# A change to a kernel

A Trainium2 kernel in Tile for eight cores. Each change is traced through the code before it is run; then its result is given, and at the end why.

## The inputs

From the reference program:

~~~python
kernel_name = 'mk_sandwich_d1_jaxref_r8_72153a'
~~~

The reference program's inputs, by name, type and shape, before any split over the cores:

~~~text
L0_attn_x: bfloat16 [2, 2048, 128]
L0_attn_wq: bfloat16 [128, 1024]
L0_attn_wk_down: bfloat16 [128, 64]
L0_attn_wv_down: bfloat16 [128, 64]
L0_attn_wk_up: bfloat16 [32, 128]
L0_attn_wv_up: bfloat16 [32, 128]
L0_attn_wo: bfloat16 [1024, 128]
L0_ffn_w1_w: bfloat16 [512, 128]
L0_ffn_w1_s: bfloat16 [512]
L0_ffn_w2_w: bfloat16 [512, 128]
L0_ffn_w2_s: bfloat16 [512]
L0_ffn_h1_w: bfloat16 [512, 512]
L0_ffn_h1_s: bfloat16 [512]
L0_ffn_h2_w: bfloat16 [512, 512]
L0_ffn_h2_s: bfloat16 [512]
L0_ffn_w3_w: bfloat16 [128, 512]
L0_ffn_w3_s: bfloat16 [128]
~~~

## The kernel

This version passes the check below.

~~~python
import numpy as np
import concourse.bass as bass
import concourse.tile as tile
from concourse import mybir
from concourse.libnrt import PhysicalAddress, get_dma_mask_from_physical, logical_to_physical_core_id
ACT = mybir.ActivationFunctionType
ALU = mybir.AluOpType
F32 = mybir.dt.float32
BF16 = mybir.dt.bfloat16
EPS = 1e-5
SCALE = 128.0 ** -0.5
def _mask(src, dst):
    return 0xFFFF if src == dst else get_dma_mask_from_physical(src, dst)
def _phys(arm, r):
    return logical_to_physical_core_id(arm.logical - arm.logical % 8 + r, arm.node_id_4)
def root_of(arm):
    dst = _phys(arm, 0)
    return PhysicalAddress.from_phys(dst, node_id=arm.node_id_4), _mask(_phys(arm, arm.logical % 8), dst)
def total_inc(arm):
    return sum(_mask(_phys(arm, r), _phys(arm, 0)).bit_count() for r in range(8))
def input_shard_spec():
    return {"L0_attn_x": ("core_a", None, None)}
def kernel(tc, ins, outs):
    nc = tc.nc
    V, S, G, PE = nc.vector, nc.scalar, nc.gpsimd, nc.tensor
    out = outs[0]
    x = ins["L0_attn_x"]
    cidx = V.snap(V.partition_id() % 4, min_val=0, max_val=3)
    import contextlib
    st = contextlib.ExitStack()
    with st:
        cp = st.enter_context(tc.sbuf_pool(name="const", bufs=1))
        wk = st.enter_context(tc.sbuf_pool(name="work", bufs=2))
        pp = st.enter_context(tc.sbuf_pool(name="probs", bufs=4))
        ps_s = st.enter_context(tc.psum_pool(name="ps_s", bufs=2))
        ps_v = st.enter_context(tc.psum_pool(name="ps_v", bufs=1))
        ps_m = st.enter_context(tc.psum_pool(name="ps_m", bufs=3))
        def const(shape, dt, name):
            return cp.tile(shape, dt, name=name)
        def misc(shape, dt):
            return ps_m.tile(shape, dt, name="misc", tag="misc")
        x_sb = [const([128, 4, 128], BF16, f"x{j}") for j in range(4)]
        xv = x[0].rearrange("(j p c) d -> j p c d", j=4, p=128)
        wq_sb = const([128, 1024], BF16, "wq")
        wkd = const([128, 64], BF16, "wkd")
        wvd = const([128, 64], BF16, "wvd")
        wku = const([32, 128], BF16, "wku")
        wvu = const([32, 128], BF16, "wvu")
        wo_sb = const([128, 8, 128], BF16, "wo")
        nc.sync.dma_start(out=x_sb[0][:], in_=xv[0])
        nc.scalar.dma_start(out=wku[:], in_=ins["L0_attn_wk_up"][:, :])
        nc.scalar.dma_start(out=wq_sb[:], in_=ins["L0_attn_wq"][:, :])
        nc.sync.dma_start(out=wkd[:], in_=ins["L0_attn_wk_down"][:, :])
        nc.sync.dma_start(out=x_sb[1][:], in_=xv[1])
        nc.scalar.dma_start(out=wvd[:], in_=ins["L0_attn_wv_down"][:, :])
        nc.sync.dma_start(out=x_sb[2][:], in_=xv[2])
        nc.sync.dma_start(out=x_sb[3][:], in_=xv[3])
        nc.sync.dma_start(out=wvu[:], in_=ins["L0_attn_wv_up"][:, :])
        nc.sync.dma_start(out=wo_sb[:], in_=ins["L0_attn_wo"].rearrange("(h e) d -> e h d", e=128))
        wn, sc = {}, {}
        for n in ("w1", "w2", "h1", "h2"):
            src = ins[f"L0_ffn_{n}_w"]
            w = const([128, 4, src.shape[1]], BF16, f"{n}n")
            nc.sync.dma_start(out=w[:], in_=src.rearrange("(p t) i -> p t i", t=4))
            s = const([128, 4], BF16, f"{n}s")
            nc.sync.dma_start(out=s[:], in_=ins[f"L0_ffn_{n}_s"].rearrange("(p t) -> p t", t=4))
            wn[n], sc[n] = w, s
        w3n = const([128, 512], BF16, "w3n")
        nc.sync.dma_start(out=w3n[:], in_=ins["L0_ffn_w3_w"][:, :])
        s3 = const([128, 1], BF16, "s3")
        nc.sync.dma_start(out=s3[:], in_=ins["L0_ffn_w3_s"].rearrange("(p t) -> p t", t=1))
        ident = const([128, 128], BF16, "ident")
        V.memset(ident[:], 1.0)
        G.affine_select(out=ident[:], in_=ident[:], compare_op=ALU.is_equal, fill=0.0,
                        base=0, pattern=[[-1, 128]], channel_multiplier=1)
        nhalf = const([128, 4], F32, "nhalf")
        V.memset(nhalf[:], -0.5)
        epst = const([128, 1], F32, "epst")
        V.memset(epst[:], EPS)
        wk4 = const([128, 2, 2, 32], BF16, "wk4")
        V.memset(wk4[:], 0.0)
        wqk = const([128, 4, 2, 2, 32], BF16, "wqk")
        V.memset(wqk[:], 0.0)
        warm = const([128, 2], F32, "warm")
        S.activation(warm[:, 0:1], epst[:], ACT.Sqrt)
        KT = [const([128, 512], BF16, f"KT{j}") for j in range(4)]
        QT = [const([128, 4, 128], BF16, f"QT{j}") for j in range(4)]
        VL = [const([128, 4, 2, 33], BF16, f"VL{j}") for j in range(4)]
        for j in range(4):
            V.memset(VL[j][:, :, :, 32:33], 1.0)
        dg = [[const([128, 2, 4, 128], BF16, f"dg{a}{t}") for t in range(4)] for a in range(2)]
        for t in range(1, 4):
            V.memset(dg[0][t][:, :, :, 0:32 * t], 0.0)
        mask4 = const([128, 4, 32], BF16, "mask4")
        V.memset(mask4[:], 1.0)
        mask = const([128, 32], BF16, "mask")
        gat = const([128, 4, 8, 128], BF16, "gat")
        res = const([128, 4, 128], BF16, "res")
        def late_consts():
            for cp_ in range(4):
                blk = mask4[32 * cp_:32 * cp_ + 32]
                G.affine_select(out=blk, in_=blk, compare_op=ALU.is_ge, fill=0.0,
                                base=-cp_, pattern=[[1, 4], [4, 32]], channel_multiplier=-4)
            V.tensor_copy(mask[:], mask4[:, bass.ds(cidx, 1), :].rearrange("p o q -> p (o q)"))
        def late_memsets():
            for t in range(1, 4):
                G.memset(dg[1][t][:, :, :, 0:32 * t], 0.0)
        def gat_memset(j):
            G.memset(gat[:, j], 0.0)
        wkuT = const([128, 32], BF16, "wkuT")
        wqT = const([128, 8, 128], BF16, "wqT")
        def prep_wqk():
            V.tensor_copy(wk4[:, :, 0, :], wkd[:].rearrange("p (g l) -> p g l", g=2))
            t = misc([128, 512], BF16)
            PE.transpose(t[:, 0:32], wku[:], ident[0:32, 0:32])
            S.copy(wkuT[:], t[:, 0:32])
            for hh in range(2):
                t = misc([128, 4, 128], BF16)
                for h in range(4):
                    PE.transpose(t[:, h, :], wq_sb[:, (4 * hh + h) * 128:(4 * hh + h + 1) * 128], ident[:])
                S.copy(wqT[:, 4 * hh:4 * hh + 4, :], t[:])
            t = misc([128, 2, 4, 32], F32)
            for h in range(8):
                PE.matmul(t[:, h // 4, h % 4, :], lhsT=wqT[:, h, :], rhs=wkuT[:], start=True, stop=True)
            S.copy(wqk[:, :, :, 0, :], t[:].rearrange("p g r l -> p r g l"))
        wvuT = const([128, 32], BF16, "wvuT")
        wvo = const([128, 2, 128], BF16, "wvo")
        def prep_wvo():
            t = misc([128, 512], BF16)
            PE.transpose(t[:, 0:32], wvu[:], ident[0:32, 0:32])
            V.tensor_copy(wvuT[:], t[:, 0:32])
            yield
            t = misc([128, 2, 128], F32)
            for h in range(8):
                g, r = h // 4, h % 4
                PE.matmul(t[32 * r:32 * r + 32, g, :], lhsT=wvuT[:], rhs=wo_sb[:, h, :], start=True, stop=True)
            m = wk.tile([128, 2], F32, name="wvom")
            V.tensor_reduce(m[:], t[:], axis=mybir.AxisListType.X, op=ALU.add)
            V.tensor_scalar(m[:], m[:], -1.0 / 128, None, op0=ALU.mult)
            for g in range(2):
                V.tensor_scalar(wvo[:, g, :], t[:, g, :], m[:, g:g + 1], None, op0=ALU.add)
            yield
        wT = {n: const([128, 4, 128], BF16, f"{n}T") for n in ("w1", "w2", "w3")}
        for n in ("h1", "h2"):
            wT[n] = const([128, 4, 4, 128], BF16, f"{n}T")
        def prep_ffn(n):
            if n == "w3":
                dgm = const([128, 128], BF16, "dg_w3")
                G.tensor_tensor(dgm[:], ident[:], s3[:].to_broadcast([128, 128]), op=ALU.mult)
                cen = const([128, 128], BF16, "cen_w3")
                G.memset(cen[:], -1.0 / 128)
                G.tensor_tensor(cen[:], cen[:], s3[:].to_broadcast([128, 128]), op=ALU.mult)
                yield
                t = misc([128, 4, 128], F32)
                wv = w3n[:].rearrange("d (p t) -> d t p", t=4)
                for ti in range(4):
                    PE.matmul(t[:, ti, :], lhsT=wv[:, ti, :], rhs=dgm[:], start=True, stop=False)
                    PE.matmul(t[:, ti, :], lhsT=wv[:, ti, :], rhs=cen[:], start=False, stop=True)
                V.tensor_copy(wT[n][:], t[:])
                yield
                return
            dgm = const([128, 4, 128], BF16, f"dg_{n}")
            if n == "w2":
                s = const([128, 4], BF16, "w2sh")
                G.tensor_scalar(s[:], sc[n][:], 0.5, None, op0=ALU.mult)
            else:
                s = sc[n]
            for t in range(4):
                G.tensor_tensor(dgm[:, t, :], ident[:], s[:, t:t + 1].to_broadcast([128, 128]), op=ALU.mult)
            yield
            if n in ("w1", "w2"):
                t = misc([128, 4, 128], F32)
                for to in range(4):
                    PE.matmul(t[:, to, :], lhsT=wn[n][:, to, :], rhs=dgm[:, to, :], start=True, stop=True)
                V.tensor_copy(wT[n][:], t[:])
                yield
            else:
                for ti in range(4):
                    t = misc([128, 4, 128], F32)
                    for to in range(4):
                        wv = wn[n][:, to, :].rearrange("o (p t) -> o t p", t=4)
                        PE.matmul(t[:, to, :], lhsT=wv[:, ti, :], rhs=dgm[:, to, :], start=True, stop=True)
                    V.tensor_copy(wT[n][:, ti], t[:])
                    yield
        def rstd_of(var_ap, n, nm):
            r = wk.tile([128, n], F32, name=f"r_{nm}")
            e = wk.tile([128, n], F32, name=f"e_{nm}")
            V.tensor_scalar(e[:], var_ap, EPS, None, op0=ALU.add)
            G.tensor_tensor(r[:], e[:], nhalf[:, 0:n], op=ALU.pow)
            return r
        def prep_chunk(j):
            head = j == 0
            stt = wk.tile([128, 4, 6], F32, name="stt")
            mv = wk.tile([128, 4, 2], F32, name="mv")
            xn = wk.tile([128, 4, 128], BF16, name="xn")
            for c in range(4):
                V.bn_stats(stt[:, c, :], x_sb[j][:, c, :])
            for c in range(4):
                V.bn_aggr(mv[:, c, :], stt[:, c, :])
            if head:
                r = wk.tile([128, 4], F32, name="r_ln0")
                S.activation(r[:], mv[:, :, 1], ACT.Sqrt, bias=epst[:, 0:1])
                S.activation(warm[:, 1:2], epst[:], ACT.Exp)
                V.reciprocal(r[:], r[:])
            else:
                r = rstd_of(mv[:, :, 1], 4, "ln0")
            yield
            tp = misc([128, 4, 128], BF16)
            for c in range(4):
                V.tensor_scalar(xn[:, c, :], x_sb[j][:, c, :], mv[:, c, 0:1], r[:, c:c + 1],
                                op0=ALU.subtract, op1=ALU.mult)
                PE.transpose(tp[:, c, :], xn[:, c, :], ident[:])
            xnT = wk.tile([128, 4, 4, 32], BF16, name="xnT")
            xqT = wk.tile([128, 128], BF16, name="xqT")
            V.tensor_copy(xqT[:], tp[:, bass.ds(cidx, 1), :].rearrange("p o q -> p (o q)"))
            if head:
                S.copy(xnT[:], tp[:].rearrange("d c (t p) -> d t c p", t=4))
            else:
                V.tensor_copy(xnT[:], tp[:].rearrange("d c (t p) -> d t c p", t=4))
            yield
            qp = misc([128, 4, 128], F32)
            for r_ in range(4):
                PE.matmul(qp[:, r_, :], lhsT=wqk[:, r_].rearrange("p a b l -> p (a b l)"), rhs=xqT[:],
                          start=True, stop=True)
            V.tensor_copy(QT[j][:], qp[:])
            yield
            kp = misc([128, 512], F32)
            PE.matmul(kp[:], lhsT=wk4[:].rearrange("p a b l -> p (a b l)"),
                      rhs=xnT[:].rearrange("d t c p -> d (t c p)"), start=True, stop=True)
            if head:
                S.copy(KT[j][:], kp[:])
            else:
                V.tensor_copy(KT[j][:], kp[:])
            yield
            vp = misc([128, 4, 2, 32], F32)
            for t in range(4):
                PE.matmul(vp[:, t].rearrange("k g l -> k (g l)"), lhsT=xnT[:, t].rearrange("d c p -> d (c p)"),
                          rhs=wvd[:], start=True, stop=True)
            V.tensor_copy(VL[j][:, :, :, 0:32], vp[:])
            yield
        x2s = [const([128, 128], F32, f"x2_{j}") for j in range(4)]
        xfT = [const([128, 128], BF16, f"xfT{j}") for j in range(4)]
        def post(j):
            on = ons[j]
            tp = misc([128, 2, 128], BF16)
            for g in range(2):
                PE.transpose(tp[:, g, :], on[:, 4 * g:4 * g + 4, :].rearrange("q r l -> q (r l)"), ident[:])
            onT = wk.tile([128, 2, 128], BF16, name="onT")
            V.tensor_copy(onT[:], tp[:])
            yield
            ap_ = misc([128, 128], F32)
            for g in range(2):
                PE.matmul(ap_[:], lhsT=onT[:, g, :], rhs=wvo[:, g, :], start=(g == 0), stop=(g == 1))
            s6 = wk.tile([128, 6], F32, name="s6")
            mv = wk.tile([128, 2], F32, name="mv1")
            V.bn_stats(s6[:], ap_[:])
            V.bn_aggr(mv[:], s6[:])
            r = rstd_of(mv[:, 1:2], 1, "ln1")
            V.scalar_tensor_tensor(x2s[j][:], ap_[:], r[:, 0:1],
                                   x_sb[j][:, bass.ds(cidx, 1), :].rearrange("p o d -> p (o d)"),
                                   op0=ALU.mult, op1=ALU.add)
            yield
            s6 = wk.tile([128, 6], F32, name="s6")
            mv = wk.tile([128, 2], F32, name="mv2")
            V.bn_stats(s6[:], x2s[j][:])
            V.bn_aggr(mv[:], s6[:])
            r = rstd_of(mv[:, 1:2], 1, "ln2")
            yield
            xf = wk.tile([128, 128], BF16, name="xf")
            V.tensor_scalar(xf[:], x2s[j][:], mv[:, 0:1], r[:, 0:1], op0=ALU.subtract, op1=ALU.mult)
            tp = misc([128, 128], BF16)
            PE.transpose(tp[:], xf[:], ident[:])
            V.tensor_copy(xfT[j][:], tp[:])
            yield
        hA = [const([128, 4, 128], BF16, f"hA{j}") for j in range(4)]
        def ffn1(j):
            pa = misc([128, 4, 128], F32)
            for t in range(4):
                PE.matmul(pa[:, t, :], lhsT=wT["w1"][:, t, :], rhs=xfT[j][:], start=True, stop=True)
            pb = misc([128, 4, 128], F32)
            for t in range(4):
                PE.matmul(pb[:, t, :], lhsT=wT["w2"][:, t, :], rhs=xfT[j][:], start=True, stop=True)
            th = wk.tile([128, 4, 128], F32, name="th")
            S.activation(th[:], pa[:], ACT.Tanh, scale=0.5)
            u = wk.tile([128, 4, 128], F32, name="u")
            V.scalar_tensor_tensor(u[:], th[:], 1.0, pa[:], op0=ALU.add, op1=ALU.mult)
            V.tensor_tensor(hA[j][:], u[:], pb[:], op=ALU.mult)
            yield
        def ffn2(j, dst):
            h = hA[j]
            for n in ("h1", "h2"):
                ph = misc([128, 4, 128], F32)
                for to in range(4):
                    for ti in range(4):
                        PE.matmul(ph[:, to, :], lhsT=wT[n][:, ti, to, :], rhs=h[:, ti, :],
                                  start=(ti == 0), stop=(ti == 3))
                h = wk.tile([128, 4, 128], BF16, name=f"g{n}")
                S.activation(h[:], ph[:], ACT.Gelu)
            pf = misc([128, 128], F32)
            for ti in range(4):
                PE.matmul(pf[:], lhsT=h[:, ti, :], rhs=wT["w3"][:, ti, :], start=(ti == 0), stop=(ti == 3))
            s6 = wk.tile([128, 6], F32, name="s6")
            mv = wk.tile([128, 2], F32, name="mv3")
            V.bn_stats(s6[:], pf[:])
            V.bn_aggr(mv[:], s6[:])
            r = rstd_of(mv[:, 1:2], 1, "ln3")
            V.scalar_tensor_tensor(dst, pf[:], r[:, 0:1], x2s[j][:], op0=ALU.mult, op1=ALU.add)
        steps = []
        for j in range(4):
            dt = [(j, j, t, True) for t in range(4)]
            ot = [(j, k, t, False) for k in range(j) for t in range(4)]
            seq = ot + dt if j == 1 else dt + ot
            steps += [(*e, i == 0, i == len(seq) - 1) for i, e in enumerate(seq)]
        N = len(steps)
        sps, Ps, pvs, ons = {}, {}, {}, {}
        def emit_s(n):
            j, jk, t, diag, first, last = steps[n]
            q0 = 32 * t if diag else 0
            w = 4 * (128 - q0)
            sps[n] = ps_s.tile([128, 2, 512], F32, name="sps")
            for g in range(2):
                PE.matmul(sps[n][:, g, 0:w], lhsT=KT[jk][64 * g:64 * g + 64, t * 128:(t + 1) * 128],
                          rhs=QT[j][64 * g:64 * g + 64, :, q0:128], start=True, stop=True)
        def emit_exp(n):
            j, jk, t, diag, first, last = steps[n]
            q0 = 32 * t if diag else 0
            w = 4 * (128 - q0)
            P = dg[j % 2][t] if diag else pp.tile([128, 2, 4, 128], BF16, name="P")
            Ps[n] = P
            S.activation(P[:, :, :, q0:128], sps[n][:, :, 0:w].rearrange("k g (r q) -> k g r q", r=4),
                         ACT.Exp, scale=SCALE)
            if diag:
                pm = P[:, :, :, q0:q0 + 32].rearrange("k g r q -> k (g r) q")
                G.tensor_tensor(pm, pm, mask[:, None, :].to_broadcast([128, 8, 32]), op=ALU.mult)
        def emit_pv(n):
            j, jk, t, diag, first, last = steps[n]
            if first:
                pvs[j] = ps_v.tile([128, 8, 33], F32, name="pv")
            pv = pvs[j]
            for h in range(8):
                g, r = h // 4, h % 4
                PE.matmul(pv[:, h, :], lhsT=Ps[n][:, g, r, :], rhs=VL[jk][:, t, g, :],
                          start=(first and h == 0), stop=last, skip_group_check=True)
            if last:
                rc = wk.tile([128, 8], F32, name="rc")
                V.reciprocal(rc[:], pv[:, :, 32])
                on = const([128, 8, 32], BF16, f"on{j}")
                V.tensor_tensor(on[:], pv[:, :, 0:32], rc[:, :, None].to_broadcast([128, 8, 32]), op=ALU.mult)
                ons[j] = on
        def run(g):
            for _ in g:
                pass
        def chain(*gs):
            for g in gs:
                yield from g
        def call(f, *a):
            f(*a)
            yield
        order = tc.manual_schedule(engines={mybir.EngineType.PE, mybir.EngineType.Activation})
        order.__enter__()
        c0 = prep_chunk(0)
        next(c0)
        prep_wqk()
        run(c0)
        late_consts()
        c1 = prep_chunk(1)
        next(c1)
        emit_s(0)
        emit_s(1)
        late_memsets()
        fill = {
            0: [c1],
            4: [chain(prep_chunk(2)), chain(prep_wvo(), prep_ffn("w1"), prep_ffn("w2"))],
            12: [prep_chunk(3), chain(*[call(gat_memset, j) for j in range(4)])],
            14: ["l0"],
            16: ["l1"],
            24: [chain(*[prep_ffn(n) for n in ("h1", "h2", "w3")])],
            27: ["l2"],
        }
        active = []
        late = {
            "l0": lambda: chain(post(0), ffn1(0)),
            "l1": lambda: chain(post(1), ffn1(1)),
            "l2": lambda: chain(post(2), ffn1(2)),
        }
        for n in range(N):
            emit_exp(n)
            if n + 2 < N:
                emit_s(n + 2)
            if n > 0:
                emit_pv(n - 1)
            active += [late[g]() if g in late else g for g in fill.get(n, [])]
            if n < 4:
                next(c1, None)
            for g in list(active):
                if next(g, "end") == "end":
                    active.remove(g)
        emit_pv(N - 1)
        for g in active:
            run(g)
        order.__exit__(None, None, None)
        run(post(3))
        run(ffn1(3))
        with tc.collective(replica_groups=[list(range(8))], shared_outs=[gat[:]], sems=4) as cc:
            for j in range(4):
                ffn2(j, res[:, j, :])
            for j in range(4):
                for arm in tc.SwitchCoreId([mybir.EngineType.Pool]):
                    rank = arm.logical % 8
                    root, emask = root_of(arm)
                    cc.remote_dma(gat[:, j, rank, :], res[:, j, :], remote_sem=cc.sems[j],
                                  pid=root.pnc, routing_id=root.rid, dma_engine_mask=emask)
                    if rank == 0:
                        cc.wait_inc(cc.sems[j], total_inc(arm), acquire=[gat[:, j]])
            for j in range(4):
                nc.sync.dma_start(
                    out=out.rearrange("b (j i c) d -> j i b (c d)", j=4, i=128)[j],
                    in_=gat[:, j].rearrange("i (b c) d -> i b (c d)", b=2))
~~~

## The check

Each version is built for the chip and then run in the instruction-level simulator with its race detector on. The run must end, and the outputs must be finite and agree with the reference within bounds. A version can fail by a data race, a semaphore race, a deadlock, NaN or inf, wrong values, a read of memory that it has not written, or a refusal by the build. The simulator fills memory that was never written with NaN and refuses most reads of bytes that still belong to an earlier tile. Tile gives a tile its slot at its first write; tiles of one tag take their slots in the order in which the code first writes them, while other ready work may be reordered; a deadlock over slots is found when the kernel is built.

## Change 1, to the kernel above

~~~diff
--- before.py
+++ after.py
@@ -26,6 +26,7 @@
     out = outs[0]
     x = ins["L0_attn_x"]
     cidx = V.snap(V.partition_id() % 4, min_val=0, max_val=3)
+    cpe = PE.snap(PE.partition_id() % 4, min_val=0, max_val=3)
     import contextlib
     st = contextlib.ExitStack()
     with st:
@@ -47,12 +48,12 @@
         wku = const([32, 128], BF16, "wku")
         wvu = const([32, 128], BF16, "wvu")
         wo_sb = const([128, 8, 128], BF16, "wo")
+        nc.scalar.dma_start(out=wq_sb[:], in_=ins["L0_attn_wq"][:, :])
         nc.sync.dma_start(out=x_sb[0][:], in_=xv[0])
-        nc.scalar.dma_start(out=wku[:], in_=ins["L0_attn_wk_up"][:, :])
-        nc.scalar.dma_start(out=wq_sb[:], in_=ins["L0_attn_wq"][:, :])
+        nc.sync.dma_start(out=wku[:], in_=ins["L0_attn_wk_up"][:, :])
         nc.sync.dma_start(out=wkd[:], in_=ins["L0_attn_wk_down"][:, :])
         nc.sync.dma_start(out=x_sb[1][:], in_=xv[1])
-        nc.scalar.dma_start(out=wvd[:], in_=ins["L0_attn_wv_down"][:, :])
+        nc.sync.dma_start(out=wvd[:], in_=ins["L0_attn_wv_down"][:, :])
         nc.sync.dma_start(out=x_sb[2][:], in_=xv[2])
         nc.sync.dma_start(out=x_sb[3][:], in_=xv[3])
         nc.sync.dma_start(out=wvu[:], in_=ins["L0_attn_wv_up"][:, :])
@@ -69,48 +70,49 @@
         nc.sync.dma_start(out=w3n[:], in_=ins["L0_ffn_w3_w"][:, :])
         s3 = const([128, 1], BF16, "s3")
         nc.sync.dma_start(out=s3[:], in_=ins["L0_ffn_w3_s"].rearrange("(p t) -> p t", t=1))
+        order = tc.manual_schedule(engines={mybir.EngineType.PE, mybir.EngineType.Activation,
+                                            mybir.EngineType.DVE, mybir.EngineType.Pool})
+        order.__enter__()
         ident = const([128, 128], BF16, "ident")
-        V.memset(ident[:], 1.0)
-        G.affine_select(out=ident[:], in_=ident[:], compare_op=ALU.is_equal, fill=0.0,
-                        base=0, pattern=[[-1, 128]], channel_multiplier=1)
         nhalf = const([128, 4], F32, "nhalf")
-        V.memset(nhalf[:], -0.5)
         epst = const([128, 1], F32, "epst")
-        V.memset(epst[:], EPS)
         wk4 = const([128, 2, 2, 32], BF16, "wk4")
-        V.memset(wk4[:], 0.0)
         wqk = const([128, 4, 2, 2, 32], BF16, "wqk")
-        V.memset(wqk[:], 0.0)
         warm = const([128, 2], F32, "warm")
-        S.activation(warm[:, 0:1], epst[:], ACT.Sqrt)
         KT = [const([128, 512], BF16, f"KT{j}") for j in range(4)]
         QT = [const([128, 4, 128], BF16, f"QT{j}") for j in range(4)]
         VL = [const([128, 4, 2, 33], BF16, f"VL{j}") for j in range(4)]
-        for j in range(4):
-            V.memset(VL[j][:, :, :, 32:33], 1.0)
         dg = [[const([128, 2, 4, 128], BF16, f"dg{a}{t}") for t in range(4)] for a in range(2)]
-        for t in range(1, 4):
-            V.memset(dg[0][t][:, :, :, 0:32 * t], 0.0)
         mask4 = const([128, 4, 32], BF16, "mask4")
-        V.memset(mask4[:], 1.0)
         mask = const([128, 32], BF16, "mask")
         gat = const([128, 4, 8, 128], BF16, "gat")
         res = const([128, 4, 128], BF16, "res")
+        V.memset(epst[:], EPS)
+        V.memset(ident[:], 1.0)
+        S.activation(warm[:, 0:1], epst[:], ACT.Sqrt)
+        G.affine_select(out=ident[:], in_=ident[:], compare_op=ALU.is_equal, fill=0.0,
+                        base=0, pattern=[[-1, 128]], channel_multiplier=1)
+        V.memset(mask4[:], 1.0)
+        V.memset(nhalf[:], -0.5)
+        V.memset(wk4[:], 0.0)
+        V.memset(wqk[:], 0.0)
+        for j in range(4):
+            V.memset(VL[j][:, :, :, 32:33], 1.0)
+        for t in range(1, 4):
+            V.memset(dg[0][t][:, :, :, 0:32 * t], 0.0)
         def late_consts():
             for cp_ in range(4):
                 blk = mask4[32 * cp_:32 * cp_ + 32]
                 G.affine_select(out=blk, in_=blk, compare_op=ALU.is_ge, fill=0.0,
                                 base=-cp_, pattern=[[1, 4], [4, 32]], channel_multiplier=-4)
-            V.tensor_copy(mask[:], mask4[:, bass.ds(cidx, 1), :].rearrange("p o q -> p (o q)"))
         def late_memsets():
             for t in range(1, 4):
-                G.memset(dg[1][t][:, :, :, 0:32 * t], 0.0)
+                V.memset(dg[1][t][:, :, :, 0:32 * t], 0.0)
         def gat_memset(j):
             G.memset(gat[:, j], 0.0)
         wkuT = const([128, 32], BF16, "wkuT")
         wqT = const([128, 8, 128], BF16, "wqT")
         def prep_wqk():
-            V.tensor_copy(wk4[:, :, 0, :], wkd[:].rearrange("p (g l) -> p g l", g=2))
             t = misc([128, 512], BF16)
             PE.transpose(t[:, 0:32], wku[:], ident[0:32, 0:32])
             S.copy(wkuT[:], t[:, 0:32])
@@ -200,37 +202,46 @@
             if head:
                 r = wk.tile([128, 4], F32, name="r_ln0")
                 S.activation(r[:], mv[:, :, 1], ACT.Sqrt, bias=epst[:, 0:1])
-                S.activation(warm[:, 1:2], epst[:], ACT.Exp)
+                V.tensor_copy(wk4[:, :, 0, :], wkd[:].rearrange("p (g l) -> p g l", g=2))
                 V.reciprocal(r[:], r[:])
             else:
                 r = rstd_of(mv[:, :, 1], 4, "ln0")
             yield
+            for c in range(4):
+                eng = V if head and c < 3 else G
+                eng.tensor_scalar(xn[:, c, :], x_sb[j][:, c, :], mv[:, c, 0:1], r[:, c:c + 1],
+                                  op0=ALU.subtract, op1=ALU.mult)
+            yield
             tp = misc([128, 4, 128], BF16)
             for c in range(4):
-                V.tensor_scalar(xn[:, c, :], x_sb[j][:, c, :], mv[:, c, 0:1], r[:, c:c + 1],
-                                op0=ALU.subtract, op1=ALU.mult)
                 PE.transpose(tp[:, c, :], xn[:, c, :], ident[:])
             xnT = wk.tile([128, 4, 4, 32], BF16, name="xnT")
-            xqT = wk.tile([128, 128], BF16, name="xqT")
-            V.tensor_copy(xqT[:], tp[:, bass.ds(cidx, 1), :].rearrange("p o q -> p (o q)"))
+            V.tensor_copy(xnT[:], tp[:].rearrange("d c (t p) -> d t c p", t=4))
+            yield
+            kp = misc([128, 512], F32)
+            qp = misc([128, 4, 128], F32)
+            def kproj():
+                PE.matmul(kp[:], lhsT=wk4[:].rearrange("p a b l -> p (a b l)"),
+                          rhs=xnT[:].rearrange("d t c p -> d (t c p)"), start=True, stop=True)
+                if head:
+                    V.tensor_copy(KT[j][:, 0:128], kp[:, 0:128])
+                else:
+                    V.tensor_copy(KT[j][:], kp[:])
+            def qproj():
+                for r_ in range(4):
+                    PE.matmul(qp[:, r_, :].rearrange("p (t i) -> p t i", t=4),
+                              lhsT=wqk[:, r_].rearrange("p a b l -> p (a b l)"),
+                              rhs=xnT[:, :, bass.ds(cpe, 1), :].rearrange("d t o p -> d t (o p)"),
+                              start=True, stop=True)
+                V.tensor_copy(QT[j][:], qp[:])
             if head:
-                S.copy(xnT[:], tp[:].rearrange("d c (t p) -> d t c p", t=4))
+                kproj()
+                qproj()
+                V.tensor_copy(KT[j][:, 128:512], kp[:, 128:512])
             else:
-                V.tensor_copy(xnT[:], tp[:].rearrange("d c (t p) -> d t c p", t=4))
-            yield
-            qp = misc([128, 4, 128], F32)
-            for r_ in range(4):
-                PE.matmul(qp[:, r_, :], lhsT=wqk[:, r_].rearrange("p a b l -> p (a b l)"), rhs=xqT[:],
-                          start=True, stop=True)
-            V.tensor_copy(QT[j][:], qp[:])
-            yield
-            kp = misc([128, 512], F32)
-            PE.matmul(kp[:], lhsT=wk4[:].rearrange("p a b l -> p (a b l)"),
-                      rhs=xnT[:].rearrange("d t c p -> d (t c p)"), start=True, stop=True)
-            if head:
-                S.copy(KT[j][:], kp[:])
-            else:
-                V.tensor_copy(KT[j][:], kp[:])
+                qproj()
+                yield
+                kproj()
             yield
             vp = misc([128, 4, 2, 32], F32)
             for t in range(4):
@@ -240,6 +251,12 @@
             yield
         x2s = [const([128, 128], F32, f"x2_{j}") for j in range(4)]
         xfT = [const([128, 128], BF16, f"xfT{j}") for j in range(4)]
+        def stats(src, nm):
+            s6 = wk.tile([128, 6], F32, name="s6")
+            mv = wk.tile([128, 2], F32, name=f"mv{nm}")
+            V.bn_stats(s6[:], src)
+            V.bn_aggr(mv[:], s6[:])
+            return mv, rstd_of(mv[:, 1:2], 1, nm)
         def post(j):
             on = ons[j]
             tp = misc([128, 2, 128], BF16)
@@ -251,23 +268,18 @@
             ap_ = misc([128, 128], F32)
             for g in range(2):
                 PE.matmul(ap_[:], lhsT=onT[:, g, :], rhs=wvo[:, g, :], start=(g == 0), stop=(g == 1))
-            s6 = wk.tile([128, 6], F32, name="s6")
-            mv = wk.tile([128, 2], F32, name="mv1")
-            V.bn_stats(s6[:], ap_[:])
-            V.bn_aggr(mv[:], s6[:])
-            r = rstd_of(mv[:, 1:2], 1, "ln1")
+            _, r = stats(ap_[:], "ln1")
+            yield
+            yield
             V.scalar_tensor_tensor(x2s[j][:], ap_[:], r[:, 0:1],
                                    x_sb[j][:, bass.ds(cidx, 1), :].rearrange("p o d -> p (o d)"),
                                    op0=ALU.mult, op1=ALU.add)
-            yield
-            s6 = wk.tile([128, 6], F32, name="s6")
-            mv = wk.tile([128, 2], F32, name="mv2")
-            V.bn_stats(s6[:], x2s[j][:])
-            V.bn_aggr(mv[:], s6[:])
-            r = rstd_of(mv[:, 1:2], 1, "ln2")
+            mv, r = stats(x2s[j][:], "ln2")
+            yield
             yield
             xf = wk.tile([128, 128], BF16, name="xf")
             V.tensor_scalar(xf[:], x2s[j][:], mv[:, 0:1], r[:, 0:1], op0=ALU.subtract, op1=ALU.mult)
+            yield
             tp = misc([128, 128], BF16)
             PE.transpose(tp[:], xf[:], ident[:])
             V.tensor_copy(xfT[j][:], tp[:])
@@ -280,36 +292,42 @@
             pb = misc([128, 4, 128], F32)
             for t in range(4):
                 PE.matmul(pb[:, t, :], lhsT=wT["w2"][:, t, :], rhs=xfT[j][:], start=True, stop=True)
+            yield
+            yield
             th = wk.tile([128, 4, 128], F32, name="th")
             S.activation(th[:], pa[:], ACT.Tanh, scale=0.5)
             u = wk.tile([128, 4, 128], F32, name="u")
             V.scalar_tensor_tensor(u[:], th[:], 1.0, pa[:], op0=ALU.add, op1=ALU.mult)
             V.tensor_tensor(hA[j][:], u[:], pb[:], op=ALU.mult)
             yield
+        def big():
+            t = ps_s.tile([128, 2, 512], F32, name="sps")
+            return t[:, 0].rearrange("p (t q) -> p t q", t=4)
         def ffn2(j, dst):
             h = hA[j]
             for n in ("h1", "h2"):
-                ph = misc([128, 4, 128], F32)
+                ph = big()
                 for to in range(4):
                     for ti in range(4):
                         PE.matmul(ph[:, to, :], lhsT=wT[n][:, ti, to, :], rhs=h[:, ti, :],
                                   start=(ti == 0), stop=(ti == 3))
-                h = wk.tile([128, 4, 128], BF16, name=f"g{n}")
-                S.activation(h[:], ph[:], ACT.Gelu)
+                yield
+                h = wk.tile([128, 4, 128], BF16, name=f"g{n}", tag=f"g{n}")
+                S.activation(h[:], ph, ACT.Gelu)
+                yield
             pf = misc([128, 128], F32)
             for ti in range(4):
                 PE.matmul(pf[:], lhsT=h[:, ti, :], rhs=wT["w3"][:, ti, :], start=(ti == 0), stop=(ti == 3))
-            s6 = wk.tile([128, 6], F32, name="s6")
-            mv = wk.tile([128, 2], F32, name="mv3")
-            V.bn_stats(s6[:], pf[:])
-            V.bn_aggr(mv[:], s6[:])
-            r = rstd_of(mv[:, 1:2], 1, "ln3")
+            yield
+            _, r = stats(pf[:], "ln3")
+            yield
             V.scalar_tensor_tensor(dst, pf[:], r[:, 0:1], x2s[j][:], op0=ALU.mult, op1=ALU.add)
+            yield
         steps = []
         for j in range(4):
             dt = [(j, j, t, True) for t in range(4)]
             ot = [(j, k, t, False) for k in range(j) for t in range(4)]
-            seq = ot + dt if j == 1 else dt + ot
+            seq = ot[:4] + [e for p in zip(dt, ot[4:8]) for e in p] + ot[8:] if j > 1 else ot + dt
             steps += [(*e, i == 0, i == len(seq) - 1) for i, e in enumerate(seq)]
         N = len(steps)
         sps, Ps, pvs, ons = {}, {}, {}, {}
@@ -356,54 +374,67 @@
         def call(f, *a):
             f(*a)
             yield
-        order = tc.manual_schedule(engines={mybir.EngineType.PE, mybir.EngineType.Activation})
-        order.__enter__()
+        def blanks(k):
+            for _ in range(k):
+                yield
         c0 = prep_chunk(0)
         next(c0)
+        next(c0)
         prep_wqk()
-        run(c0)
+        c1 = prep_chunk(1)
+        next(c0)
         late_consts()
-        c1 = prep_chunk(1)
         next(c1)
+        next(c1)
+        next(c0)
+        V.tensor_copy(mask[:], mask4[:, bass.ds(cidx, 1), :].rearrange("p o q -> p (o q)"))
+        S.activation(warm[:, 1:2], epst[:], ACT.Exp)
         emit_s(0)
         emit_s(1)
-        late_memsets()
+        next(c0)
+        next(c1)
+        next(c1)
         fill = {
             0: [c1],
-            4: [chain(prep_chunk(2)), chain(prep_wvo(), prep_ffn("w1"), prep_ffn("w2"))],
-            12: [prep_chunk(3), chain(*[call(gat_memset, j) for j in range(4)])],
-            14: ["l0"],
-            16: ["l1"],
-            24: [chain(*[prep_ffn(n) for n in ("h1", "h2", "w3")])],
-            27: ["l2"],
+            3: [prep_chunk(2), call(late_memsets)],
+            2: [prep_wvo()],
+            5: [lambda: post(0)],
+            9: [prep_ffn("w1")],
+            11: [prep_chunk(3), prep_ffn("w2")],
+            13: [lambda: post(1), chain(*[call(gat_memset, j) for j in range(4)])],
+            14: [lambda: ffn1(0)],
+            20: [prep_ffn("h1")],
+            21: [lambda: ffn1(1)],
+            25: [lambda: post(2)],
+            26: [chain(prep_ffn("h2"), prep_ffn("w3"))],
+            33: [lambda: ffn1(2)],
         }
         active = []
-        late = {
-            "l0": lambda: chain(post(0), ffn1(0)),
-            "l1": lambda: chain(post(1), ffn1(1)),
-            "l2": lambda: chain(post(2), ffn1(2)),
-        }
         for n in range(N):
             emit_exp(n)
             if n + 2 < N:
                 emit_s(n + 2)
             if n > 0:
                 emit_pv(n - 1)
-            active += [late[g]() if g in late else g for g in fill.get(n, [])]
-            if n < 4:
-                next(c1, None)
+            active += [g() if callable(g) else g for g in fill.get(n, [])]
             for g in list(active):
                 if next(g, "end") == "end":
                     active.remove(g)
         emit_pv(N - 1)
         for g in active:
             run(g)
-        order.__exit__(None, None, None)
-        run(post(3))
-        run(ffn1(3))
         with tc.collective(replica_groups=[list(range(8))], shared_outs=[gat[:]], sems=4) as cc:
-            for j in range(4):
-                ffn2(j, res[:, j, :])
+            f2 = [ffn2(j, res[:, j, :]) for j in range(3)]
+            p3 = post(3)
+            f3 = chain(ffn1(3), ffn2(3, res[:, 3, :]))
+            seq = [f2[0], p3, f2[1], p3, f2[0], f2[0], f2[1], f2[2], p3, p3, f2[0], f2[0], f2[1], f2[2], p3, p3, f2[2],
+                   f2[1], f2[1], f2[0], p3, f2[2], f2[0], p3, f3, f2[1], f2[1], f3, f3, f2[2], f2[2], f3, f2[1], f2[2], f2[2]]
+            for g in seq:
+                next(g, None)
+            for g in f2:
+                run(g)
+            run(f3)
+            order.__exit__(None, None, None)
             for j in range(4):
                 for arm in tc.SwitchCoreId([mybir.EngineType.Pool]):
                     rank = arm.logical % 8
~~~

### Trace

1. The diff, hunk by hunk.
   - `cpe` is a PE-side snap of the core index.
   - The `wku` and `wvd` loads move to the sync queue, and `wq_sb` goes first on scalar.
   - `manual_schedule` opens before the memsets and now names PE, Activation, DVE and Pool. The memsets are regrouped after the `const` calls.
   - `late_consts` loses the `mask` copy, which moves to the preamble. `late_memsets` goes from G to V. The `wk4` copy moves into `prep_chunk(0)`.
   - `prep_chunk`: `xn` gets its own step and is partly on G. `xqT` is gone, and `qp` reads `xnT` at `cpe`. `kp` and `qp` live in closures (tag `misc`).
   - `stats` is factored out. `post` holds `ap_` (tag `misc`) over two yields.
   - `ffn1` holds `pa` and `pb` (tag `misc`) over two yields. `ffn2` becomes a generator, with `ph` from `ps_s` (tag `sps`).
   - `seq` is reordered, the preamble and `fill` are rewritten, and the tail interleaves `f2`, `p3` and `f3` inside the collective.

2. PSUM space. `ps_s` has 2 slots of `[128, 2, 512]` F32, which is 4096 bytes or two banks each, so 4 banks. `ps_v` takes 1 and `ps_m` takes 3. The sum is 8, the number of banks per partition that the Trainium skill's PSUM page gives. No pool line changes, so `misc` still has exactly three slots.

3. Preamble operands. Is each byte written before its first read?
   - `epst` is memset before the Sqrt warm-up, and `ident` before `affine_select`.
   - `wk4` is zeroed, then filled in the first `next(c0)`, and read by `kproj` in the fourth.
   - `prep_wqk` fills `wqk` before `qproj`.
   - `mask4` is selected in `late_consts`, and `mask` is copied after that and before `emit_exp(0)`.
   - `emit_s(0)` and `emit_s(1)` read KT[0] columns 0:256. Columns 0:128 and 128:512 are both copied in the same head step, which precedes them.

   Closed by `V.tensor_copy(KT[j][:, 128:512], kp[:, 128:512])`.

4. The query slice. `xnT[:, :, bass.ds(cpe, 1), :]` is [128, 4, 1, 32], flattened to 4 by 32 = 128 columns in order t, p. The old `xqT` took chunk `cidx` with 128 columns q = 32t + p. The order is the same, and the output view `(t i)` matches. The moving operand is bf16 in SBUF. The values are kept.

5. G now runs `tensor_scalar` on `x_sb`, `mv` and `r`, writing `xn`. All are in SBUF, so the ban on GpSimd touching PSUM is respected. `late_memsets` on V writes `dg[1]` at n=3, and its first diagonal use is step 8.

6. Steps by hand. The lengths are 4 (j=0), 8 (j=1), 12 (j=2) and 16 (j=3), so N=40, with j=1 at 4..11, j=2 at 12..23 and j=3 at 24..39. For j=2, `ot[:4]` plus four pairs gives 12. For j=3, 4+8+4 gives 16. No step is lost. The first step of j>0 is off-diagonal and spans all 128 queries, so `start` at h==0 clears the bits and each column is then overwritten.

7. Are chunk results in time?
   - c1 has made QT[1] before the loop, KT[1] at n=0 and VL[1] at n=1. `emit_s(4)` falls at n=2.
   - Chunk 2 starts at n=3: stats 3, xn 4, transpose 5, `qproj` 6, `kproj` 7, `vp` 8. `emit_s(12)` is at n=10.
   - Chunk 3 starts at n=11: stats 11, xn 12, transpose 13, `qproj` 14, `kproj` 15, `vp` 16. `emit_s(24)` is at n=22.
   - `post(1)` at 13 needs `ons[1]`, made by `emit_pv(11)` at n=12.

   All closed.

8. Which `misc` tiles now outlive a loop trip? `ap_` is written in post's second step and last read by `V.scalar_tensor_tensor(x2s[j][:], ap_[:], ...` two trips later. `pa` and `pb` are written in ffn1's first step and last read two trips later. With three slots and up to three long-lived tiles, can a fourth be requested meanwhile?

9. First overlap candidate, `post(0)` added at n=5: tp at 5, `ap_` at 6, blank at 7, read at 8. Chunk 2 uses one short tile per trip at 6, 7 and 8. At most two are live, so this closes.

10. Second candidate, n=13 to 16. `post(1)` runs tp at 13, `ap_` at 14, a blank at 15 and the read at 16. `ffn1(0)` is entered at n=14: `pa` and `pb` at 14, a blank at 15, and Tanh, `u` and `hA` at 16. The order in `active` is chunk 3 (added at 11), `post(1)` (13), the gat chain, then `ffn1(0)` (14).
    - n=14: chunk 3 writes `qp` and copies it to QT[3], so that tile is done. Then come `ap_`, `pa` and `pb`: three slots, all held.
    - n=15: chunk 3 comes first: `kproj()` has PE write `kp`, its first write and so the moment of its slot. It is a fourth tile.

11. Can a slot come free without `kp`?
    - `ap_` is released after the `V.scalar_tensor_tensor` of n=16.
    - `pa` is released after `V.scalar_tensor_tensor(u[:], th[:], 1.0, pa[:], ...` of n=16.
    - `pb` is released after `V.tensor_tensor(hA[j][:], u[:], pb[:], ...` of n=16.

    All three are on DVE, and DVE is now in the `manual_schedule` set. On DVE, `V.tensor_copy(KT[j][:], kp[:])` of n=15 stands before them, and it waits for PE's write of `kp`. PE waits for a slot, and the slot waits for DVE. The cycle closes.

12. Could it be escaped? If `kp` took its slot at its `misc` call in n=14, then `kp`, `ap_`, `pa` and `pb` would still be four live tiles at `pb`. In the previous version DVE was outside the ordered set, and `ap_`, `pa` and `pb` were consumed in the step that made them, so nothing comparable arose. The assumption used is that `manual_schedule` keeps the written order on the engines it names; its body is not printed.

13. The rest, briefly. In the tail, `ph` tiles hold `sps` slots across one yield. `seq` opens h1 for f2[0] and f2[1], evacuates both in turn, and then opens f2[2], so at most two are live at that point. `gh1` and `gh2` have two slots each. None of this is reached if the build stops at n=15.

14. Weighing. The DVE/PE cycle at trip 15 is fixed by program order and does not depend on timing. No data or semaphore fault is seen before it. The forecast is a deadlock over the three `misc` slots, found when the kernel is built. The remaining doubt is whether the ordered set really pins DVE.

Verdict before the run: it deadlocks (chance of passing: 8 in 100).

### Result

The version deadlocked.

~~~text
concourse.bass_interp.DeadlockException: Deadlock detected!
Tile misc_689 (needed by I-731, InstMatmult from kernel.py::224) is waiting for a slot of tag 'misc' (without tag= or offset=, a tile's tag is its name) of pool 'ps_m' (bufs=3); all of that tag's slots are held by misc_696, misc_708, misc_713.
If the tiles on a line above must be live at the same time, raise bufs= for their tag or give some of them another tag.
Core 0, ins I-732, InstTensorCopy from kernel.py::229 deadlocked waiting for instruction I-731, InstMatmult from kernel.py::224 to complete in instruction I-732
Core 0, ins I-737, InstMatmult from kernel.py::340 deadlocked waiting for instruction I-731, InstMatmult from kernel.py::224 to start in instruction I-737
Core 0, ins I-738, InstMatmult from kernel.py::340 deadlocked waiting for instruction I-737, InstMatmult from kernel.py::340 to start in instruction I-738
Core 0, ins I-739, InstMatmult from kernel.py::360 deadlocked waiting for instruction I-738, InstMatmult from kernel.py::340 to start in instruction I-739
Core 0, ins I-740, InstMatmult from kernel.py::360 deadlocked waiting for instruction I-739, InstMatmult from kernel.py::360 to start in instruction I-740
Core 0, ins I-741, InstMatmult from kernel.py::360 deadlocked waiting for instruction I-739, InstMatmult from kernel.py::360 to start in instruction I-741
Core 0, ins I-742, InstMatmult from kernel.py::360 deadlocked waiting for instruction I-741, InstMatmult from kernels/tile
~~~

## Trying a fix

Steps 10 and 11 of the trace found it. `misc_689` is the chunk 3 `kp` that `kproj()` has matmul I-731 write at n=15; the copy I-732 waits for it. The holders `misc_696`, `misc_708` and `misc_713` match `ap_`, `pa` and `pb`. Entering `ffn1(0)` at n=14 is the fault.

~~~diff
--- before.py
+++ after.py
@@ -403,5 +403,5 @@
             11: [prep_chunk(3), prep_ffn("w2")],
             13: [lambda: post(1), chain(*[call(gat_memset, j) for j in range(4)])],
-            14: [lambda: ffn1(0)],
+            16: [lambda: ffn1(0)],
             20: [prep_ffn("h1")],
             21: [lambda: ffn1(1)],
~~~

At n=16 `vp` is copied and `ap_` read before `pa` and `pb` are written; both end at n=18, and chunk 3 needs no further tile. An entry at n=15 would block `vp`. Later, `ffn1(1)` with `h1` reaches three `misc` tiles, and the tail reaches three with two `pf` tiles and a transpose, then with one `pf`, `pa` and `pb`. The `sps` tiles stay at two. A hidden fault in the ordered tail or collective is the remaining risk. Chance of passing: 82 in 100.

The patched version passed the check.

The run confirms that entering `ffn1(0)` at n=16 removes the deadlock and that the ordered tail and collective pass the check; the patched version was not run on a chip. The patch cures the fault and keeps both yields of `ffn1`. It gives up only the earlier entry of `ffn1(0)`, by two trips. Dropping the two yields after `pb` would by the code also free `pa` and `pb` within n=14; no run tested that.

## Why change 1 failed

The rule is the check's own: a tile takes its slot at its first write, and the message shows three written tiles still holding theirs, as they must until their last reads. With every slot held, those last reads may not all stand, on an ordered engine, behind the reader of a tile that still needs a slot. Before the change DVE was outside `manual_schedule`, and `ap_`, `pa` and `pb` were read in the step that wrote them.

On a chip. The build stops while the instructions are being ordered, so no program exists and nothing reaches a chip.

The trace in hindsight. Steps 10 and 11 hold and decided the case, and the pass of the patched version, which moves only the entry of `ffn1(0)`, bears them out. Step 12 rested on the unprinted body of `manual_schedule`; I-737, a later matmul, waiting for I-731 shows the order kept on PE, and the deadlock itself fits DVE being held likewise. An early slot for `kp` is also settled: misc_689 still lacks one while later-numbered tiles hold all three. Step 13's `sps` count was not reached by the failing run; the patched version went through the tail and passed.

To carry over. When a change holds PSUM tiles of one tag across yields and also fixes the order of the engine that frees them, list trip by trip which tiles are live at each first write. Where they hold every slot, check that at least one release does not stand behind the next tile's reader on that engine.
